# Two-layer relational graph attention with residual and layer normalisation

A Trainium2 kernel in Tile, and a series of changes to it. Each change is traced through the code, then its result is given.

The printed phases run under `with tc.manual_schedule():`, which keeps each engine's instructions in the order in which the code issues them. `phase1` multiplies node blocks by the first layer's weights into `tab1` while it gathers attention terms; `phase2` gathers `tab1` rows, sums them per block in PSUM and builds `tab2`. `phase3` gathers `tab2` rows, forms the softmax weights of up to 17 slots of 128 edges per block, sums them in `acc` and normalises the result. `phase2` and `phase3` key their block steps to slot numbers through `when`, so work on adjacent blocks is interleaved. Pool tags with a fixed `bufs` and tracked tile accesses order the engines against each other.

## The inputs

The reference program's inputs, by name, type and shape:

~~~text
x: float32 [3125, 768]
src: int32 [53125]
dst: int32 [53125]
edge_type_3: int32 [53125]
L0_gnn_W1: float32 [3, 768, 768]
L0_gnn_q1: float32 [768, 4]
L0_gnn_k1: float32 [768, 4]
L0_gnn_b1: float32 [768]
L0_gnn_W2: float32 [3, 768, 768]
L0_gnn_q2: float32 [768, 1]
L0_gnn_k2: float32 [768, 1]
L0_gnn_b2: float32 [768]
~~~

## The kernel

This version passes the check below. Parts that the changes do not touch are left out, as marked.

~~~python
from contextlib import ExitStack
import concourse.bass as bass
import concourse.tile as tile
from concourse import mybir
from concourse._compat import with_exitstack
from concourse.masks import make_identity
F32 = mybir.dt.float32
F32R = mybir.dt.float32r
F16 = mybir.dt.float16
BF = mybir.dt.bfloat16
I32 = mybir.dt.int32
AF = mybir.ActivationFunctionType
ALU = mybir.AluOpType
AX = mybir.AxisListType
ENG = mybir.EngineType
PSUM = bass.MemoryType.PSUM
DRAM = bass.MemoryType.DRAM
P = 128
NEG_SLOPE = 0.2
EPS = 1e-16
LN_EPS = 1e-5
BIG = float(2**100)
NOWHERE = 1 << 13
GRP = 8
def _index(ap):
    return bass.IndirectOffsetOnAxis(ap=ap, axis=0)
SL = 17
CAP = SL * P
SLF = 14
FRONT = 256
BACK = CAP + P + 256
WHOLE = (17, 25)
# ... lines 33 to 42 left out
):
    nc = tc.nc
    N, D = x.shape
    R = layers[0]["W"].shape[0]
    E = src.shape[0]
    NB = (N + P - 1) // P
    NP = NB * P
    DT = D // P
    HALF = D // 2
# ... lines 52 to 54 left out
    EP = 125
    ET = E // EP
    assert EP * ET == E and D % P == 0 and H1 == 4 and l2["H"] == 1 and R == 3
    RW = D + 4
    HW = RW // 2
    CW = F1 + 1
    LL = FRONT + E + BACK
    NK = (NB - 1) * SL + SLF
    V, S, G, T = nc.vector, nc.scalar, nc.gpsimd, nc.tensor
    OOB = float(1 << 20)
    dram = ctx.enter_context(tc.tile_pool(name="fdram", bufs=1, space=DRAM))
    keep = ctx.enter_context(tc.tile_pool(name="keep", bufs=1))
    first_rows = {0: 0, 1: 1, 2: 2}
    ed_d = dram.tile([4, LL], F32, name="ed_d")
    dr_d = dram.tile([1, LL], BF, name="dr_d")
    tab1 = dram.tile([NP * R, RW], F32, name="ftab1")
    tab2 = dram.tile([(N + P) * R, RW], F32, name="ftab2")
    kt1 = dram.tile([NP * R, 4], F32, name="kt1")
    xb_d = dram.tile([NP + P, D], F32, name="xb_d")
    q1_d = dram.tile([NP + P, H1 * R * 3], BF, name="q1_d")
    w2_d = dram.tile([R * DT * P, 2 * D], F32, name="w2_d")
    ident = keep.tile([P, P], F32, name="fident")
    make_identity(nc, ident)
    row = keep.tile([P, P], F32, name="frow")
    G.iota(row, pattern=[[1, P]], base=0, channel_multiplier=0, allow_small_or_imprecise_dtypes=True)
    col = keep.tile([P, 1], F32, name="fcol")
    G.iota(col, pattern=[[0, 1]], base=0, channel_multiplier=1, allow_small_or_imprecise_dtypes=True)
    rel3 = keep.tile([P, R, 3], F32, name="rel3")
    for r in range(R):
        V.memset(rel3[:, r, :], float(r))
    starts = keep.tile([1, 3, 32], I32, name="starts")
    V.memset(starts, 0)
    n_all = keep.tile([P, NB + 1], F32, name="n_all")
    V.memset(n_all, 0.0)
    s_all = keep.tile([P, NB + 1], F32, name="s_all")
    V.memset(s_all, 0.0)
    cols = keep.tile([P, NB + 1], F32, name="cols")
    V.tensor_copy(cols[:, 0:1], col)
    bad = keep.tile([1, 2], F32, name="bad")
    oidx = keep.tile([P, 1], I32, name="oidx")
    flag = keep.tile([1, 1], I32, name="flag")
    ridx = keep.tile([P, NB, SL], I32, name="ridx")
    rfirst = keep.tile([P, len(first_rows), SL], I32, name="rfirst")
    dl = keep.tile([P, NB, SL + 1], F32, name="fdl")
    rel = keep.tile([P, NB, SL], F32, name="rel")
    pall = keep.tile([P, NB, SL, H1], F32, name="pall")
    q2s = keep.tile([P, NB, R, 3], BF, name="q2s")
    wkq2 = keep.tile([P, R * DT, 2], F32, name="wkq2")
    def split3(to, q, work, shape):
        c = work.tile(shape, F32, name="c3", bufs=2)
        V.tensor_copy(to[0], q)
        V.tensor_sub(c, q, to[0])
        V.tensor_copy(to[1], c)
        c2 = work.tile(shape, F32, name="c3", bufs=2)
        V.tensor_sub(c2, c, to[1])
        V.tensor_copy(to[2], c2)
    class Buffers:
        def __init__(self):
            w = [("W", i) for i in range(R * DT)]
            self.waiting = w[:10] + [("x", 0)] + w[10:] + [("x", b) for b in range(1, NB)]
            self.spare = list(range(6))
            self.at = {}
        def __getitem__(self, key):
            t = share[self.at[key]]
            return t if key[0] == "row" else t[:, :D]
        def want(self, *key):
            self.waiting.insert(0, key)
            self.go()
        def free(self, *key):
            self.spare.append(self.at.pop(key))
            self.go()
# ... lines 126 to 137 left out
    def prepare(work, bank, wide, half):
        def tile_(dt):
            return work.tile([EP, ET], dt, name="e", bufs=6)
# ... lines 141 to 143 left out
        cnt = work.tile([EP, 2], F32, name="cnt")
        pad = work.tile([P, 4, BACK // P], F32, name="pad")
        padb = work.tile([P, BACK // P], BF, name="padb")
        front = work.tile([P, 4, FRONT // P], F32, name="front")
# ... lines 148 to 151 left out
        ones = work.tile([EP, 1], F32, name="ones")
        V.memset(ones, 1.0)
        yield
        def store(to, t):
            G.dma_start(to[FRONT:FRONT + E].rearrange("(p t) -> p t", p=EP), t)
        dB = tile_(F32)
# ... lines 158 to 202 left out
    def transposes(psum, blocks):
        pts = []
        for i in range(DT // 2):
            pt = psum.tile([P, 2, 2 * P], F32, name=f"pt{i}", bufs=2)
# ... lines 207 to 211 left out
    def split_parts(work, pts, w, name="t"):
        parts = []
        for i, pt in enumerate(pts):
            H, L = (work.tile([P, 2, w if name != "t" else 2 * P], F32R, name=f"{name}{s}{i}",
# ... lines 216 to 219 left out
        return parts
    def times(to, a, parts):
        w = to.shape[-1]
        n = 0
# ... lines 224 to 228 left out
    def weights_kq(buf, work, psum, bank, wk, kqs, wH, wL, nodes, more):
        kqr = work.tile([P, DT, 2, H1], F32, name="kqr", bufs=1)
# ... lines 231 to 248 left out
        def product(m, parts):
            r, t = divmod(2 * m, DT)
            pk = bank[:, :2 * P]
            times(pk, kqs, parts)
            sm = work.tile([P, 2 * P], F32, name="sm", bufs=2)
            S.copy(sm[:16], pk[:16, :2 * P])
            return r, t, sm
        def place(r, t, sm):
# ... lines 257 to 259 left out
            g = work.tile([P, 2, 16], F32, name="g16", bufs=2)
            V.tensor_copy(g, pb[:, :32].rearrange("p (c k) -> p c k", c=2))
            w = work.tile([P, 2, 8], F32, name="w8", bufs=2)
# ... lines 263 to 265 left out
        M = R * DT // 2
# ... lines 267 to 277 left out
    def nodes_kq(buf, pre, work, psum, bank, wk, kqs, wH, wL, qq, more, edges_ready):
        NCH = NB // 2 + 1
        def chunk(m):
            return (2 * m - 1, min(2, NB + 1 - 2 * m)) if m else (0, 1)
# ... lines 282 to 289 left out
        def product(m, parts):
            w = chunk(m)[1] * P
            pk = bank[:, :w]
            times(pk, wk, parts)
            sm = work.tile([P, 2 * P], F32, name="sm", bufs=2)
            S.copy(sm[:48, :w], pk[:48])
            return sm
        def place(m, sm):
            b, nb = chunk(m)
            pb = bank[:, 2 * P:]
            if m >= NCH - 2:
                pb = psum.tile([P, 2, 2 * P], F32, name="pt0", bufs=2)[:, 0, :]
            for c in range(nb):
                T.transpose(pb[:, c * 48:(c + 1) * 48], sm[:48, c * P:(c + 1) * P], ident[:48, :48])
            g = work.tile([P, 2, 48], F32, name="g48", bufs=2)
            S.copy(g[:, :nb], pb[:, :48 * nb].rearrange("p (c k) -> p c k", c=nb))
            kk = pre.tile([P, 2, R, H1], F32, name="kk", bufs=2)
# ... lines 307 to 314 left out
        def first(i):
# ... lines 316 to 319 left out
            if i == 0:
                po[g] = psum.tile([P, 512], F32, name="po", bufs=1)
# ... lines 322 to 340 left out
        def fill(n):
            for _, i in zip(range(n), left):
                first(i)
        def begin(m):
            if m in (-5, 0):
                got[len(got)] = turn(len(got))
            fill(early.get(m, 0))
# ... lines 348 to 362 left out
        yield
    def base(b):
        return SLF + (b - 1) * SL if b else 0
    def slots(b):
        return SL if b else SLF
    def slot(k):
        return divmod(k - SLF + SL, SL) if k >= SLF else (0, k)
    ends = {base(b) + slots(b) - 1 for b in range(NB)}
    regs = {}
    def gather_rows(to, tab, b, j):
        i = ridx[:, b]
        if b in first_rows:
            i = rfirst[:, first_rows[b]]
        return G.indirect_dma_start(out=to, out_offset=None, in_=tab, in_offset=_index(i[:, j:j + 1]),
                                    bounds_check=NP * R - 1, oob_is_err=False)
    def start(b, into):
        if b == 0:
            return 0
        if b not in into:
            into[b] = nc.sync.value_load(starts[0:1, 0, b:b + 1], min_val=0, max_val=E)
        return into[b]
    def nodes(b, t):
        if b == 0:
            return t[0:P]
        return t[bass.ds(nc.sync.value_load(starts[0:1, 1, b:b + 1], min_val=0, max_val=N), P)]
    def at(t, rw, off, ap, s):
        c = t[rw:rw + 1, bass.ds(s + (FRONT + off), 1)]
        return bass.AP(tensor=c.tensor, offset=c.offset, ap=ap)
    a_st = {}
    xs = {}
    def a_load(pre, b):
        s = a_st[b] = {}
        r0 = start(b, regs)
        s["T"] = pre.tile([3 * (SL + 1), P], F32, name="T", bufs=2)
        nc.sync.dma_start(s["T"], at(ed_d, 0, 0, [[LL, 3], [P, SL + 1], [1, P]], r0))
    def a_load2(work, b):
        s = a_st[b]
        r0 = start(b, regs)
        s["sT"] = work.tile([P, CAP], BF, name="sT", bufs=2)
        nc.sync.dma_start(s["sT"], at(dr_d, 0, 0, [[0, P], [1, CAP]], r0))
        s["q"] = work.tile([P, H1 * R * 3], BF, name="q1", bufs=2)
        nc.sync.dma_start(s["q"], nodes(b, q1_d))
    def x_load(pre, b):
        n = min(P, N - b * P)
        xs[b] = pre.tile([P, D], F32, name="xr", bufs=1)
        if n < P:
            V.memset(xs[b], 0.0)
        nc.sync.dma_start(xs[b][:n], x[b * P:b * P + n, :])
# ... lines 411 to 419 left out
    def phase1(pre, work, psum, wH, wL, qq):
        kts = [work.tile([P, SL, H1], F32, name=f"kt{i}", bufs=1) for i in range(3)]
        als = [work.tile([P, SL + 2, H1], F32, name=f"al{i}", bufs=1) for i in range(2)]
        for t in als + kts:
            V.memset(t, 0.0)
        rows = share[:3]
# ... lines 426 to 428 left out
        gathered = {}
        behind = mybir.DependencyInfo(mybir.DependencyClass.Sync, mybir.DependencyReason.DATA)
        def a_window(b):
            s = st[b]
            s["f"] = work.tile([H1 * SL, 3 * P + 1], F32, name="w", bufs=2)
            nc.sync.dma_start(s["f"], at(ed_d, 3, -P - 1, [[P, SL], [0, H1], [1, 3 * P + 1]], start(b, regs)))
        def a_index(b):
            s = st[b]
            pT = s["pi"] = psum.tile([P, 512], F32, name="pT", bufs=1)
            n = 3 * (SL + 1)
            T.transpose(pT[:, :n], s["T"], ident[:n, :n])
        def a_index2(b):
# ... lines 441 to 444 left out
            inv = work.tile([P, SL], F32, name="inv", bufs=2)
# ... lines 446 to 451 left out
            s["lim"] = work.tile([P, 1], F32, name="lim", bufs=2)
            V.tensor_scalar(s["lim"], n_all[:, b:b + 1], float(P), float(N), op0=ALU.add, op1=ALU.min)
        def a_next(b):
# ... lines 455 to 460 left out
            own = work.tile([P, 1], F32, name="own", bufs=2)
            V.tensor_sub(own, m, n)
            s["cnt"] = work.tile([P, 1], F32, name="cnt", bufs=2)
            junk = work.tile([P, SL], F32, name="inv", bufs=2)
            V.tensor_scalar(junk, dl[:, b, :SL], own, 0.0, op0=ALU.is_lt, op1=ALU.add, accum_out=s["cnt"])
        def a_next2(b):
# ... lines 467 to 473 left out
            low = work.tile([P, 1], I32, name="low", bufs=2)
# ... lines 475 to 477 left out
        def a_last():
            V.tensor_scalar(oidx, n_all[:, NB - 1:NB], col, None, op0=ALU.add)
            V.tensor_scalar(starts[0:1, 2, :NB], n_all[0:1, :NB], float(N - P), None, op0=ALU.min)
            more = work.tile([1, 2], F32, name="more", bufs=1)
# ... lines 482 to 485 left out
        def a_gather(b, j):
            gathered[b, j] = gather_rows(kts[b % 3][:, j, :], kt1, b, j).ins
        def a_q(b):
            s = st[b]
            V.tensor_scalar(s["sT"], s["sT"], cols[:, b:b + 1], None, op0=ALU.is_equal)
            s["oh"] = work.tile([P, SL, R * 3], F32, name="oh", bufs=2)
            V.tensor_tensor(s["oh"], rel[:, b, :, None].to_broadcast([P, SL, R * 3]),
                            rel3.rearrange("p r s -> p (r s)")[:, None, :].to_broadcast([P, SL, R * 3]),
                            op=ALU.is_equal)
        def a_q2(b):
            s = st[b]
            pq = psum.tile([P, 2, 512], F32, name="pq", bufs=1)
# ... lines 498 to 503 left out
        def a_q3(b):
# ... lines 505 to 508 left out
            tq = work.tile([P, SL, H1, R * 3], F32, name="tq", bufs=1)
# ... lines 510 to 514 left out
            s["qe"] = work.tile([P, SL, H1], F32, name="qe", bufs=2)
            V.tensor_reduce(s["qe"], tq, AX.X, ALU.add)
        def a_alpha(b):
            s = st[b]
            a = work.tile([P, SL, H1], F32, name="a", bufs=2)
            V.tensor_add(a, s["qe"], kts[b % 3])
            s["al"] = als[b % 2]
            V.scalar_tensor_tensor(s["al"][:, 1:SL + 1, :], a, NEG_SLOPE, a, op0=ALU.mult, op1=ALU.max)
        def a_max(b):
            s = st[b]
            pa = psum.tile([P, 512], F32, name="pa", bufs=1)
            for c in range(3):
                T.transpose(pa[:H1 * SL, c * P:(c + 1) * P],
                            s["al"].rearrange("p j h -> p (j h)")[:, c * H1:(c + SL) * H1], ident)
            s["pa"] = pa
        def a_scan(b):
            s = st[b]
            pa, f = s["pa"], s["f"]
            F, B = (share[i][:H1 * SL, b % 2 * HW:b % 2 * HW + n] for i, n in ((7, 3 * P), (8, 2 * P)))
# ... lines 534 to 536 left out
            s["e"] = work.tile([H1 * SL, P], F32, name="e", bufs=2)
            V.tensor_sub(s["e"], pa[:H1 * SL, P:2 * P], B[:, :P])
            S.activation(s["e"], s["e"], AF.Exp)
        def a_back(b):
            s = st[b]
            T.transpose(s["pa"][:, 3 * P:3 * P + H1 * SL], s["e"], ident[:H1 * SL, :H1 * SL])
        def a_put(b):
            V.tensor_copy(pall[:, b].rearrange("p j h -> p (j h)"), st.pop(b)["pa"][:, 3 * P:3 * P + H1 * SL])
# ... lines 545 to 548 left out
        def d_turn(b):
            xr = xs.pop(b)
            xt[b] = work.tile([P, 2, DT, P], F32R, **spare.get(b, dict(name="xT", bufs=2)))
            pt = psum.tile([P, 2, 512], F32, name="px", bufs=1)
            for t in range(DT):
                T.transpose(pt[:, t // 3, (t % 3) * P:(t % 3 + 1) * P], xr[:, t * P:(t + 1) * P], ident)
            p3 = pt[:, :, :3 * P]
            st["x", b] = xr, p3
        def d_split(b):
            xr, p3 = st.pop(("x", b))
            xT = xt[b].rearrange("p s (c t) n -> p s c (t n)", c=2)
            S.copy(xT[:, 0], p3)
            V.tensor_sub(xT[:, 1], p3, xT[:, 0].bitcast(F32))
            xb = share[4][:, :D]
            V.tensor_add(xb, xr, b2r)
            nc.sync.dma_start(xb_d[b * P:(b + 1) * P, :], xb)
        def d_group(n, b, r, c):
            g, k = divmod(n, 6)
            po = psum.tile([P, 512], F32, name="po", bufs=2)
            xT = xt[b]
            n = 0
            for t in range(DT):
                i = r * DT + t
                sl = slice(c * HALF, (c + 1) * HALF)
                for s, w in ((0, wH), (0, wL), (1, wH)):
                    m = T.matmul(po[:, :HALF], xT[:, s, t, :], w[:, i, sl], start=(n == 0), stop=(n == 3 * DT - 1))
                    if n % 6 == 0:
                        tc.add_manual_dep(m.ins, gathered[g, (3 * k + n // 6) * slots(g) // 18].name, behind,
                                          reason="an even load")
                    n += 1
            st["po", b, r, c] = po
        n_rows = []
        def d_row(b, r, c):
            po = st.pop(("po", b, r, c))
            if c == 0:
                n_rows.append(b)
            o = rows[len(n_rows) % 3]
            to = o.rearrange("p (h f) -> p h f", h=H1)[:, 2 * c:2 * c + 2, :F1]
            S.copy(to, po[:, :HALF].rearrange("p (h f) -> p h f", h=2))
            if c == 1:
                nc.sync.dma_start(
                    tab1[b * P * R:(b + 1) * P * R, :].rearrange("(p r) f -> p r f", r=R)[:, r, :], o)
                if b == 1:
                    nc.sync.dma_start(tab2[N * R:, :].rearrange("(p r) f -> p r f", r=R)[:, r, :], o)
        w2 = {}
        kq2 = work.tile([P, 2, D], F32, name="kq2", bufs=1)
        def w_load(i):
            if i == 0:
                for s, name in ((0, "k"), (1, "q")):
                    nc.sync.dma_start(kq2[:, s, :], l2[name].rearrange("f h -> h f").to_broadcast([P, D]))
            r, t = divmod(i, DT)
            w2[i] = share[3][:, :D]
            nc.sync.dma_start(w2[i], l2["W"][r, t * P:(t + 1) * P, :])
        def w_split(i):
            w = w2.pop(i)
            hl = work.tile([P, 2, D], F32R, name="w2hl", bufs=1)
            S.copy(hl[:, 0, :], w)
            V.tensor_sub(hl[:, 1, :], w, hl[:, 0, :].bitcast(F32))
            for s in range(2):
                j = work.tile([P, D], BF, name="w2j", bufs=1)
                V.scalar_tensor_tensor(j, w, 1.0, kq2[:, s, :], op0=ALU.mult, op1=ALU.mult,
                                       accum_out=wkq2[:, i, s:s + 1])
            nc.sync.dma_start(w2_d[i * P:(i + 1) * P, :].rearrange("p (s f) -> p s f", s=2), hl.bitcast(F32))
# ... lines 612 to 618 left out
        q1s = work.tile([P, NB, H1 * R, 3], BF, name="q1s", bufs=1)
        split3([q1s[:, :, :, i] for i in range(3)], qq.rearrange("p b h r -> p b (h r)"), work, [P, NB, H1 * R])
        nc.sync.dma_start(q1_d[:NP, :].rearrange("(b p) k -> p b k", p=P), q1s.rearrange("p b k s -> p b (k s)"))
        nc.sync.dma_start(q1_d[NP:, :], als[0].rearrange("p j h -> p (j h)")[:, :H1 * R * 3 // 2].bitcast(BF))
        d_turn(1)
# ... lines 624 to 627 left out
        def a_gathers(b):
            for j in range(slots(b)):
                a_gather(b, j)
        def a_loads(b):
            a_load(pre, b)
        def a_loads2(b):
            a_load2(work, b)
        def x_next(b):
            x_load(pre, b)
        GB = NB - 4
# ... lines 638 to 655 left out
        for n in range(max(ev) + 1):
# ... lines 657 to 679 left out
            if n < len(groups):
                d_group(n, *groups[n])
            if 0 < n <= len(groups):
                d_row(*groups[n - 1])
    def phase2(work, psum, wH, wL):
        bias1 = work.tile([P, D], F32, name="fbias1", bufs=1)
# ... lines 686 to 688 left out
        NG = len(gs)
        rows = [work.tile([P, RW], F32, name=f"r2_{i}", bufs=1) for i in range(3)]
# ... lines 691 to 697 left out
        def gather(k):
            b, j = slot(k)
            gather_rows(gs[k % NG], tab1, b, j)
        def whole(k):
            return k < 8 and k % 2 == 1
        def high(k):
            b, j = slot(k)
            g = gs[k % NG]
            if whole(k):
                sel = work.tile([P, H1, P], F32, name="L", bufs=3)
# ... lines 708 to 712 left out
            H = work.tile([P, RW], F32R, name="H", bufs=4)
# ... lines 714 to 716 left out
            sel = work.tile([P, P], F32R, name="sel", bufs=4)
            (V if k % 3 == 0 else G).tensor_scalar(sel, row, dl[:, b, j:j + 1], None, op0=ALU.is_equal)
            st[k] = [sel, H]
        def low(k):
            if whole(k):
                return
            b, j = slot(k)
            g = gs[k % NG]
            H = st[k][1]
            L = work.tile([P, RW], F32R, name="L", bufs=3)
            for h in range(H1):
                c = slice(h * CW, (h + 1) * CW)
                V.scalar_tensor_tensor(L[:, c], g[:, c], pall[:, b, j, h:h + 1], H[:, c].bitcast(F32),
                                       op0=ALU.mult, op1=ALU.subtract)
            st[k].append(L)
        def sums(k):
            b, j = slot(k)
            if j == 0:
                blk[b] = {"acc": psum.tile([P, 2, 512], F32, name="acc", bufs=2)}
# ... lines 736 to 748 left out
        def e_y(b):
            s = blk[b]
            acc = s["acc"][:, :, :HW].rearrange("p c (h f) -> p c h f", h=2)
            rz = work.tile([P, 2, 2], F32, name="rz", bufs=2)
            V.tensor_scalar(rz, acc[:, :, :, F1], EPS, None, op0=ALU.add)
            V.reciprocal(rz, rz)
            y = s["y"] = work.tile([P, D], F32, name="y", bufs=1)
# ... lines 756 to 759 left out
        def e_x(b):
            s = blk[b]
            s["ey"] = work.tile([P, D], F32, name="ey", bufs=1)
            S.activation(s["ey"], s["y"], AF.Exp)
        def e_h(b):
            s = blk[b]
            V.tensor_scalar(s["ey"], s["ey"], 1.0, -1.0, op0=ALU.min, op1=ALU.add)
            V.scalar_tensor_tensor(s["ey"], s["y"], 0.0, s["ey"], op0=ALU.max, op1=ALU.add)
        def e_t(b):
            s = blk[b]
            pt = psum.tile([P, 2, 512], F32, name="pt", bufs=1)
            s["hT"] = work.tile([P, 2, DT, P], F32R, name="hT", bufs=2)
            for t in range(DT):
                T.transpose(pt[:, t // 3, (t % 3) * P:(t % 3 + 1) * P], s["ey"][:, t * P:(t + 1) * P], ident)
            s["pt"] = pt
        def e_s(b):
            s = blk[b]
            p3 = s["pt"][:, :, :3 * P]
            hT = s["hT"].rearrange("p s (c t) n -> p s c (t n)", c=2)
            S.copy(hT[:, 0], p3)
        def e_s2(b):
            s = blk[b]
            p3 = s["pt"][:, :, :3 * P]
            hT = s["hT"].rearrange("p s (c t) n -> p s c (t n)", c=2)
            V.tensor_sub(hT[:, 1], p3, hT[:, 0].bitcast(F32))
        def d_part(b, r, c, i):
            s = blk[b]
            if i == 0:
                s["po", r, c] = psum.tile([P, 512], F32, name="po", bufs=2)
# ... lines 789 to 795 left out
        def d_row(b, r, c):
            s = blk[b]
            wd = HW if c == 0 else HALF
            po = s["po", r, c]
            o = s["o"] = rows[(b * R + r) % 3] if c == 0 else s["o"]
            S.copy(o[:, c * HW:c * HW + wd], po[:, :wd])
            if c == 0:
                if r == 0:
                    s["q"] = work.tile([P, R], F32, name="q2", bufs=2)
                V.tensor_copy(s["q"][:, r:r + 1], po[:, HALF + 1:HW])
            else:
                nc.sync.dma_start(nodes(b, tab2.rearrange("(n r) f -> n r f", r=R))[:, r, :], o)
        def d_q(b):
            split3([q2s[:, b, :, i] for i in range(3)], blk[b]["q"], work, [P, R])
        ev = {}
        def when(k, f, *a):
            ev.setdefault(k, []).append((f, a))
        LAG = 8
        first = SLF + LAG - 1
        for d, f in ((0, e_h), (1, e_t), (1, e_s), (1, e_s2)):
            when(first + d, f, order[0])
        for i, b in enumerate(order):
            e = SLF + i * SL + LAG
            if i > 0:
                for d, f in ((0, e_y), (1, e_x), (2, e_h), (3, e_t), (4, e_s), (4, e_s2)):
                    when(e + d, f, b)
            e += 6
            for m in range(6 * R):
                rc = divmod(m // 3, 2)
                k = e + m * SL // (6 * R) if i else first + 2 + m * (SL + 6) // (6 * R)
                when(k, d_part, b, *rc, m % 3)
                if m % 3 == 2:
                    when(k + 1, d_row, b, *rc)
            when(e + 2 + SL, d_q, b)
        for k in range(max(ev) + 1):
            if k < NK:
                gather(k)
# ... lines 833 to 848 left out
    def x_load3(b):
        nc.sync.dma_start(xbs[b % len(xbs)], nodes(b, xb_d))
    def phase3(work, psum):
        for i in range(2):
            xbs.append(work.tile([P, D], F32, name=f"xb3_{i}", bufs=1))
            x_load3(len(xbs) - 1)
        NG = 36
        gs = work.tile([P, NG, RW], F32, name="G", bufs=1)
        als = [work.tile([P, SL + 2], F32, name=f"al2_{i}", bufs=1) for i in range(2)]
# ... lines 858 to 860 left out
        st = {}
        whole_dep = mybir.DependencyInfo(mybir.DependencyClass.Sync, mybir.DependencyReason.DATA)
        stored = []
        one = work.tile([1, P], BF, name="one", bufs=1)
        V.memset(one, 1.0)
        def gather(k):
            b, j = slot(k)
            gather_rows(gs[:, k % NG, :], tab2, b, j)
        def a_load(b):
            s = blk[b] = {}
            r0 = start(b, regs)
            s["f"] = work.tile([SL, 3 * P + 1], F32, name="f", bufs=2)
            nc.sync.dma_start(s["f"], at(ed_d, 3, -P - 1, [[P, SL], [1, 3 * P + 1]], r0))
            s["d"] = work.tile([1, CAP], BF, name="d", bufs=2)
            nc.sync.dma_start(s["d"], at(dr_d, 0, 0, [[CAP, 1], [1, CAP]], r0))
        def a_spread(b, i):
            s = blk[b]
            if i == 0:
                s["sT"] = work.tile([P, CAP], BF, name="sT", bufs=1)
            n = min(4, SL - 4 * i) * P
            bc = psum.tile([P, 512], F32, name="bc", bufs=2)
            T.matmul(bc[:, :n], one, s["d"][:, 4 * i * P:4 * i * P + n], start=True, stop=True)
            s["bc", i] = bc, n
        def a_spread2(b, i):
            s = blk[b]
            bc, n = s["bc", i]
            S.copy(s["sT"][:, 4 * i * P:4 * i * P + n], bc[:, :n])
        def a_q(b):
            s = blk[b]
            V.tensor_scalar(s["sT"], s["sT"], cols[:, b:b + 1], None, op0=ALU.is_equal)
            s["oh"] = work.tile([P, SL, R * 3], F32, name="oh", bufs=2)
            V.tensor_tensor(s["oh"], rel[:, b, :, None].to_broadcast([P, SL, R * 3]),
                            rel3.rearrange("p r s -> p (r s)")[:, None, :].to_broadcast([P, SL, R * 3]),
                            op=ALU.is_equal)
        def a_q2(b):
            s = blk[b]
            nq = R * 3
            pq = s["pq"] = psum.tile([P, 512], F32, name="pq", bufs=1)
# ... lines 899 to 901 left out
        def a_q3(b):
            s = blk[b]
            oh = s["oh"]
            V.tensor_mul(oh, oh, s["pq"][:, :SL * R * 3].rearrange("p (j k) -> p j k", j=SL))
            s["qe"] = work.tile([P, SL], F32, name="qe", bufs=2)
            V.tensor_reduce(s["qe"], oh, AX.X, ALU.add)
        def a_alpha(b):
            s = blk[b]
            a = work.tile([P, SL], F32, name="a", bufs=2)
# ... lines 911 to 920 left out
        def a_turn(b):
            pa = blk[b]["pa"] = psum.tile([P, 512], F32, name="pa", bufs=1)
            for c in range(3):
                T.transpose(pa[:SL, c * P:(c + 1) * P], als[b % 2][:, c:c + SL], ident)
        def a_scan(b):
            s = blk[b]
            pa, f = s["pa"], s["f"]
            F = work.tile([SL, 3 * P], F32, name="F", bufs=1)
            V.tensor_tensor_scan(F, f[:, 0:3 * P], pa[:SL, :3 * P], -3e38, op0=ALU.add, op1=ALU.max)
            B = work.tile([SL, 2 * P], F32, name="B", bufs=1)
            V.tensor_tensor_scan(B[:, ::-1], f[:, P + 1:3 * P + 1][:, ::-1], F[:, P:3 * P][:, ::-1], -3e38,
                                 op0=ALU.add, op1=ALU.max)
            s["e"] = work.tile([SL, P], F32, name="e", bufs=2)
            V.tensor_sub(s["e"], pa[:SL, P:2 * P], B[:, :P])
        def a_exp(b):
            e = blk[b]["e"]
            S.activation(e, e, AF.Exp)
        def a_back(b):
            s = blk[b]
            T.transpose(s["pa"][:, 3 * P:3 * P + SL], s["e"], ident[:SL, :SL])
        def a_put(b):
            s = blk[b]
            s["p"] = work.tile([P, SL], F32, name="p2", bufs=3)
            V.tensor_copy(s["p"], s["pa"][:, 3 * P:3 * P + SL])
            s["np"] = work.tile([P, SL], F32, name="np2", bufs=3)
            V.tensor_scalar(s["np"], s["pa"][:, 3 * P:3 * P + SL], -1.0, None, op0=ALU.mult)
        def whole(k):
            return k % 3 == 0 if late(k) else k * WHOLE[0] % WHOLE[1] < WHOLE[0]
        def late(k):
            return k >= NK - SL
        def high(k):
# ... lines 952 to 954 left out
            if whole(k):
                sel = work.tile([P, P], F32, name="selp", bufs=4)
                S.activation(sel, row, AF.Abs, bias=dl[:, b, j:j + 1], scale=-1.0)
                S.activation(sel, sel, AF.Relu, bias=p, scale=blk[b]["np"][:, j:j + 1])
                st[k] = [sel, g]
                return
            H = work.tile([P, RW], F32R, name="H", bufs=4)
            S.activation(H, g, AF.Copy, scale=p)
            sel = work.tile([P, P], F32R, name="sel", bufs=4)
            (G if late(k) else V).tensor_scalar(sel, row, dl[:, b, j:j + 1], None, op0=ALU.is_equal)
            st[k] = [sel, H]
        def low(k):
            if whole(k):
                return
            b, j = slot(k)
            g = gs[:, k % NG, :]
            L = work.tile([P, RW], F32R, name="L", bufs=3)
            V.scalar_tensor_tensor(L, g, blk[b]["p"][:, j:j + 1], st[k][1].bitcast(F32), op0=ALU.mult, op1=ALU.subtract)
            st[k].append(L)
        def sums(k):
            b, j = slot(k)
            sel, *parts = st.pop(k)
            if j == 0:
                blk[b]["acc"] = psum.tile([P, 2, 512], F32, name="acc", bufs=2)
# ... lines 979 to 983 left out
        def e_y(b):
            s = blk[b]
            acc = s["acc"]
            rz = work.tile([P, 1], F32, name="rz", bufs=2)
# ... lines 988 to 992 left out
        def e_n(b):
            s = blk[b]
            y = s["y"]
            stats = work.tile([P, 2, V.BN_STATS_DIM], F32, name="stats", bufs=2)
            for c in range(2):
                V.bn_stats(stats[:, c, :], y[:, c * HALF:(c + 1) * HALF])
            s["mv"] = work.tile([P, V.BN_AGGR_DIM], F32, name="mv", bufs=2)
            V.bn_aggr(s["mv"], stats)
            s["sd"] = work.tile([P, 1], F32, name="sd", bufs=2)
            V.tensor_scalar(s["sd"], s["mv"][:, 1:2], LN_EPS, None, op0=ALU.add)
        def e_sd(b):
            sd = blk[b]["sd"]
            S.activation(sd, sd, AF.Sqrt)
        def e_low(b):
            s = blk[b]
            sd = s["sd"]
            V.reciprocal(sd, sd)
            s["low"] = work.tile([P, 1], F32, name="low", bufs=2)
            V.scalar_tensor_tensor(s["low"], s["mv"][:, 0:1], -1.0, sd, op0=ALU.mult, op1=ALU.mult)
        def e_out(b):
# ... lines 1013 to 1023 left out
            if b > 0:
                tc.add_manual_dep(i.ins, stored[-1].name, whole_dep, reason="the next group's rows go over this one's")
            stored.append(i.ins)
        ev = {}
        def when(k, f, *a):
            ev.setdefault(k, []).append((f, a))
        LAG = SL + 11
        for b in range(NB):
            when(max(base(b) - 12, 0), a_load, b)
            for i in range(5):
                when(max(base(b) - 4, 2) + 2 * i, a_spread, b, i)
                when(max(base(b) - 4, 2) + 1 + 2 * i, a_spread2, b, i)
            for d, f in ((10, a_q), (11, a_q2), (12, a_q3)):
                when(max(base(b) - 4, 2) + d, f, b)
            e = base(b) + slots(b)
            for d, f in ((2, a_alpha), (3, a_turn), (4, a_scan), (5, a_exp), (6, a_back), (7, a_put)):
                when(e + d, f, b)
            if b + len(xbs) < NB:
                when(e + LAG + 20, x_load3, b + len(xbs))
            for d, f in ((1, e_y), (2, e_n), (5, e_sd), (6, e_low), (8, e_out)):
                when(e + LAG + d, f, b)
# ... lines 1045 to 1055 left out
    with tc.manual_schedule():
        with tc.tile_pool(name="share", bufs=1) as pool:
            share = [pool.tile([P, RW], F32, name=f"share{i}") for i in range(9)]
            two = pall.rearrange("p b j h -> p (b j h)")
            xbs = [t[:, :D] for t in share] + [two[:, i * D:(i + 1) * D] for i in range(2)]
            with tc.tile_pool(name="wbuf", bufs=1) as wbuf:
                wH = wbuf.tile([P, R * DT, D + 2], F32R, name="wH")
                wL = wbuf.tile([P, R * DT, D + 2], F32R, name="wL")
                with tc.tile_pool(name="pre", bufs=1) as pre:
                    qq = pre.tile([P, NB, H1, R], F32, name="qq")
                    with tc.tile_pool(name="work0", bufs=1) as work, tc.tile_pool(
                        name="psum0", bufs=1, space=PSUM
                    ) as psum:
                        bank = psum.tile([P, 512], F32, name="bank")
                        bits = prepare(work, bank, share[8], share[6].bitcast(BF))
                        def more(n):
                            for _ in range(n):
                                next(bits, None)
                        buf = Buffers()
                        more(1)
                        wk, kqs = (work.tile([P, DT, P], F32R, name=n) for n in ("wk", "kqs"))
                        def edges_ready():
                            more(100)
                            a_load(pre, 0)
# ... lines 1080 to 1082 left out
                    with tc.tile_pool(name="work1", bufs=1) as work, tc.tile_pool(
# ... lines 1084 to 1086 left out
                with tc.tile_pool(name="work2", bufs=1) as work, tc.tile_pool(name="psum2", bufs=1, space=PSUM) as psum:
                    phase2(work, psum, wH, wL)
            with tc.tile_pool(name="work3", bufs=1) as work, tc.tile_pool(name="psum3", bufs=1, space=PSUM) as psum:
# ... lines 1090 to 1101 left out
):
    nc = tc.nc
    N, D = x.shape
    R = layers[0]["W"].shape[0]
    E = src.shape[0]
    NB = (N + P - 1) // P
    NP = NB * P
    DT = D // P
    HALF = D // 2
    EP = 125
    ET = E // EP
    assert EP * ET == E and D % P == 0
    NS = (E + NB * P) // P + 1
    NSP = (NS + GRP - 1) // GRP * GRP
    GG, GJ = 17, 25
    assert GG * GJ == ET
    dram = ctx.enter_context(tc.tile_pool(name="dram", bufs=1, space=DRAM))
    const = ctx.enter_context(tc.tile_pool(name="const", bufs=1))
    wpool = ctx.enter_context(tc.tile_pool(name="wpool", bufs=1))
    ident = const.tile([P, P], F32, name="ident")
    make_identity(nc, ident)
    ident16 = const.tile([P, P], BF, name="ident16")
    nc.vector.tensor_copy(ident16, ident)
    row = const.tile([P, P], F32, name="row")
    nc.gpsimd.iota(row, pattern=[[1, P]], base=0, channel_multiplier=0,
                   allow_small_or_imprecise_dtypes=True)
    col = const.tile([P, 1], F32, name="col")
    nc.gpsimd.iota(col, pattern=[[0, 1]], base=0, channel_multiplier=1,
                   allow_small_or_imprecise_dtypes=True)
    rec = const.tile([P, NS, 4], I32, name="rec")
    dl = const.tile([P, NS], F32, name="dl")
    first = const.tile([P, NS], F32, name="first")
    dest = const.tile([P, NS], I32, name="dest")
    rec_d = dram.tile([P * NS, 4], I32, name="rec_d")
    drow_d = dram.tile([NSP, P], BF, name="drow_d")
    def load_weights(ly):
        H = ly["H"]
        w = wpool.tile([P, DT, R, 2, HALF + 4], F32, name="w")
        kq = wpool.tile([P, DT, 2, H], F32, name="kq")
# ... lines 1141 to 1149 left out
    def attention_weights(ly, w, kq, work, psum):
        H = ly["H"]
        for r in range(R):
            for t in range(DT):
                wT = work.tile([P, DT, P], F32, name="wT")
                for g in range(2):
                    pt = psum.tile([P, 512], F32, name="pt")
# ... lines 1157 to 1159 left out
                pk = psum.tile([P, 512], F32, name="po", bufs=4)
# ... lines 1161 to 1164 left out
    def table_rows(ly, work):
        H = ly["H"]
        F = D // H
        rows = [work.tile([P, D + 2 * H], F32, name=f"row{i}", bufs=1) for i in range(3)]
        for t in rows:
            nc.vector.memset(t[:, 0:H * (F + 1)].rearrange("p (h f) -> p h f", h=H)[:, :, F:F + 1], 1.0)
        return rows
    def dense(ly, block, w, rows, tab, qtab, work, psum, before=None):
        H = ly["H"]
        F = D // H
        CW = HALF + H
        RW = D + 2 * H
        HC = max(H // 2, 1)
        n_rows = 0
        ahead = []
        for b in range(NB):
# ... lines 1181 to 1184 left out
            xT = work.tile([P, DT, P], F32, name="xT", bufs=2)
            for g in range(2):
                pt = psum.tile([P, 512], F32, name="pt")
# ... lines 1188 to 1190 left out
            qt = work.tile([P, R, 4], F32, name="qt", bufs=2)
            for r in range(R):
                o = rows[n_rows % 3]
                n_rows += 1
                for c in range(2):
                    po = psum.tile([P, 512], F32, name="po", bufs=4)
# ... lines 1197 to 1213 left out
    def count_edges(prep):
        srci = prep.tile([EP, ET], I32, name="srci")
        dsti = prep.tile([EP, ET], I32, name="dsti")
        eti = prep.tile([EP, ET], I32, name="eti")
        for t, a in ((dsti, dst), (srci, src), (eti, etype)):
            nc.scalar.dma_start(t, a.rearrange("(p t) -> p t", p=EP))
        pad = prep.tile([P, NS, 4], I32, name="pad")
# ... lines 1221 to 1224 left out
        blk = prep.tile([EP, ET], I32, name="blk")
        nc.vector.tensor_single_scalar(blk, dsti, 7, op=ALU.logical_shift_right)
        erec = prep.tile([EP, ET, 4], I32, name="erec")
# ... lines 1228 to 1231 left out
        oh = prep.tile([EP, NB, ET], BF, name="oh")
        nc.vector.tensor_tensor(oh, blk[:, None, :].to_broadcast([EP, NB, ET]),
                                row[:EP, :NB, None].to_broadcast([EP, NB, ET]), op=ALU.is_equal)
        s = prep.tile([EP, NB, ET], F32, name="s")
# ... lines 1236 to 1242 left out
        cnt = prep.tile([EP, NB], F16, name="cnt")
        nc.vector.tensor_copy(cnt, s[:, :, ET - 1])
        below = prep.tile([EP, EP], F16, name="below")
        nc.vector.tensor_scalar(below, row[:EP, :EP], col[:EP], None, op0=ALU.is_gt)
        ones = prep.tile([EP, P], F16, name="ones")
        nc.vector.memset(ones, 1.0)
        return dict(erec=erec, oh=oh, s=s, cnt=cnt, below=below, ones=ones)
    def place_edges(prep, psum, erec, oh, s, cnt, below, ones):
        pc = psum.tile([P, 2, 64], F32, name="pc", bufs=1)
        nc.tensor.matmul(pc[:, 0, :NB], ones, cnt, start=True, stop=True)
        nc.tensor.matmul(pc[:EP, 1, :NB], below, cnt, start=True, stop=True)
        ni = prep.tile([P, NB], I32, name="ni")
        nc.vector.tensor_scalar(ni, pc[:, 0, :NB], float(P - 1), None, op0=ALU.add)
        nc.vector.tensor_single_scalar(ni, ni, 7, op=ALU.logical_shift_right)
        nf = prep.tile([P, NB], F32, name="nf")
        nc.vector.tensor_scalar(nf, ni, 1.0, None, op0=ALU.max)
        start = prep.tile([P, NB + 1], F32, name="start")
# ... lines 1260 to 1262 left out
        base = prep.tile([EP, NB], F32, name="base")
# ... lines 1264 to 1267 left out
        place = prep.tile([EP, ET], F32, name="place")
        nc.vector.tensor_reduce(place, s.rearrange("p b t -> p t b"), AX.X, ALU.add)
        pi = prep.tile([EP, ET], I32, name="pi")
        nc.vector.tensor_copy(pi, place)
        lo = prep.tile([EP, ET], I32, name="lo")
        hi = prep.tile([EP, ET], I32, name="hi")
        nc.vector.tensor_single_scalar(lo, pi, P - 1, op=ALU.bitwise_and)
        nc.vector.tensor_single_scalar(hi, pi, 7, op=ALU.logical_shift_right)
        to = prep.tile([EP, ET], I32, name="to")
# ... lines 1277 to 1284 left out
        ks = prep.tile([P, NS], F32, name="ks")
        nc.gpsimd.iota(ks, pattern=[[1, NS]], base=0, channel_multiplier=0,
                       allow_small_or_imprecise_dtypes=True)
        ks1 = prep.tile([P, NS], F32, name="ks1")
        nc.vector.tensor_scalar(ks1, ks, 1.0, None, op0=ALU.add)
        sb = prep.tile([P, NS], F32, name="sb")
        last = prep.tile([P, NS], F32, name="last")
# ... lines 1292 to 1304 left out
    def read_slots(prep, psum, scattered):
        i = nc.gpsimd.dma_start(rec, rec_d.rearrange("(p k) c -> p k c", k=NS))
        whole = mybir.DependencyInfo(mybir.DependencyClass.Sync, mybir.DependencyReason.DATA)
        for j in scattered:
            tc.add_manual_dep(i.ins, j.name, whole, reason="every record is in place")
        nc.vector.tensor_copy(dl, rec[:, :, 2])
        for k0 in range(0, NSP, P):
            n = min(P, NSP - k0)
            m = min(n, NS - k0)
            pd = psum.tile([P, P], F32, name="pd", bufs=1)
            nc.tensor.transpose(pd[:m, :], dl[:, k0:k0 + m], ident)
            dr = prep.tile([P, P], BF, name="dr", bufs=2)
# ... lines 1317 to 1320 left out
    def edges(ly, tab, qtab, agg, work, psum):
        H = ly["H"]
        F = D // H
        RW = D + 2 * H
        AW = D + H if H > 1 else RW
        m_old = work.tile([P, H], F32, name="m", bufs=6)
        nc.vector.memset(m_old, 0.0)
        acc = work.tile([P, AW], F32, name="acc", bufs=5)
# ... lines 1329 to 1331 left out
        def load(k):
            if k % GRP == 0:
                st["drow"] = work.tile([P, GRP, P], BF, name="drow", bufs=3)
                nc.sync.dma_start(st["drow"], drow_d[k:k + GRP, :][None, :, :].to_broadcast([P, GRP, P]))
            g = work.tile([P, RW], F32, name="g", bufs=11)
            nc.gpsimd.indirect_dma_start(out=g, out_offset=None, in_=tab, in_offset=_index(rec[:, k, 0:1]))
            q = work.tile([P, 4], F32, name="q", bufs=5)
            nc.gpsimd.indirect_dma_start(out=q, out_offset=None, in_=qtab, in_offset=_index(rec[:, k, 1:2]))
            st[k] = {"g": g, "q": q, "drow": st["drow"][:, k % GRP, :]}
        def scores(k):
            s = st[k]
            al = work.tile([P, H], F32, name="al", bufs=7)
            nc.vector.tensor_add(al, s["g"][:, RW - H:RW], s["q"][:, :H])
            nc.vector.scalar_tensor_tensor(al, al, NEG_SLOPE, al, op0=ALU.mult, op1=ALU.max)
            sT = work.tile([P, P], F32, name="sT", bufs=6)
            nc.vector.tensor_scalar(sT, s["drow"], col, None, op0=ALU.is_equal)
            pen = work.tile([P, P], BF, name="pen", bufs=4)
            nc.vector.tensor_scalar(pen, s["drow"], col, -BIG, op0=ALU.not_equal, op1=ALU.mult)
            sel = work.tile([P, P], F32, name="sel", bufs=7)
            nc.vector.tensor_scalar(sel, row, dl[:, k:k + 1], None, op0=ALU.is_equal)
            s.update(al=al, sT=sT, pen=pen, sel=sel)
        def by_node(k):
            s = st[k]
            pa = psum.tile([P, H, P], F32, name="pa", bufs=2)
# ... lines 1356 to 1361 left out
        def maxima(k):
            s = st[k]
            tm = work.tile([P, H], F32, name="tm", bufs=2)
            nc.vector.tensor_reduce(tm, s["pa"], AX.X, ALU.max)
            m = work.tile([P, H], F32, name="m", bufs=6)
            f = first[:, k:k + 1]
            nc.vector.scalar_tensor_tensor(m, state["m"], f, tm, op0=ALU.add, op1=ALU.max)
            fall = work.tile([P, H], F32, name="fall", bufs=3)
            nc.vector.scalar_tensor_tensor(fall, state["m"], f, m, op0=ALU.add, op1=ALU.subtract)
            sc = work.tile([P, H], F32, name="sc", bufs=6)
# ... lines 1372 to 1374 left out
        def by_edge(k):
            s = st[k]
            pm = psum.tile([P, H], F32, name="pm", bufs=2)
            nc.tensor.matmul(pm, s["sT"], s["m"], start=True, stop=True)
            s.update(pm=pm)
        def weights(k):
            s = st[k]
            ex = work.tile([P, H], F32, name="ex", bufs=3)
            nc.vector.tensor_sub(ex, s["al"], s["pm"])
            p = work.tile([P, H], F32, name="p", bufs=3)
            nc.scalar.activation(p, ex, AF.Exp)
            sw = work.tile([P, H, P], F32, name="sw", bufs=3)
# ... lines 1387 to 1389 left out
        def sums(k):
            s = st[k]
            po = psum.tile([P, 2, 512], F32, name="po", bufs=2)
# ... lines 1393 to 1405 left out
        def gather_up(k):
            s = st[k]
            acc = work.tile([P, AW], F32, name="acc", bufs=5)
# ... lines 1409 to 1421 left out
        def store(k):
            i = nc.gpsimd.indirect_dma_start(out=agg, out_offset=_index(dest[:, k:k + 1]), in_=st.pop(k)["acc"],
                                             in_offset=None, bounds_check=NP - 1, oob_is_err=False)
            if k < NS - stages[-1][1]:
                tc.declare_no_dep(i.ins, group=ly["name"], reason="each block is stored once")
            tc.add_to_no_dep_group(ly["name"], i.ins)
# ... lines 1428 to 1434 left out
    def per_node(ly, n, a, plus, work):
        H = ly["H"]
        F = D // H
        rz = work.tile([P, H], F32, name="rz", bufs=3)
# ... lines 1439 to 1441 left out
        y = work.tile([P, D], F32, name="y", bufs=3)
# ... lines 1443 to 1447 left out
    def spread_bias(ly, work):
        b = work.tile([P, D], F32, name="bias", bufs=1)
        nc.scalar.dma_start(b, ly["b"][None, :].to_broadcast([P, D]))
        return b
    l1, l2 = layers
    def tables(n, ly):
        RW = D + 2 * ly["H"]
        AW = D + ly["H"] if ly["H"] > 1 else RW
        return (dram.tile([R * NP, RW], F32, name=f"tab{n}"), dram.tile([R * NP, 4], F32, name=f"qtab{n}"),
                dram.tile([NP, AW], F32, name=f"agg{n}"))
# ... lines 1458 to 1460 left out
    with tc.tile_pool(name="prep", bufs=1) as prep, tc.tile_pool(name="dwork", bufs=2) as work, tc.tile_pool(
        name="dpsum", bufs=2, space=PSUM
    ) as psum:
        tail = prep.tile([P, D], F32, name="tail")
        nc.vector.memset(tail, 0.0)
        def x_block(b):
            n = min(P, N - b * P)
            t = work.tile([P, D], F32, name="xb", bufs=4) if n == P else tail
            nc.sync.dma_start(t[:n], x[b * P:b * P + n, :])
            return t
# ... lines 1471 to 1478 left out
    with tc.tile_pool(name="ework", bufs=2) as work, tc.tile_pool(name="epsum", bufs=2, space=PSUM) as psum:
        w2, kq2 = load_weights(l2)
        edges(l1, tab1, qtab1, agg1, work, psum)
    with tc.tile_pool(name="dwork2", bufs=2) as work, tc.tile_pool(name="dpsum2", bufs=2, space=PSUM) as psum:
        bias1 = spread_bias(l1, work)
        def h_block(b):
            n = min(P, N - b * P)
            a = work.tile([P, agg1.shape[1]], F32, name="a", bufs=3)
            nc.sync.dma_start(a[:n], agg1[b * P:b * P + n, :])
            y = per_node(l1, n, a, bias1, work)
            low = work.tile([P, D], F32, name="low", bufs=2)
# ... lines 1490 to 1492 left out
            h = work.tile([P, D], F32, name="h", bufs=4)
# ... lines 1494 to 1499 left out
    with tc.tile_pool(name="ework2", bufs=2) as work, tc.tile_pool(name="epsum2", bufs=2, space=PSUM) as psum:
        edges(l2, tab2, qtab2, agg2, work, psum)
    with tc.tile_pool(name="fwork", bufs=3) as work:
        bias2 = spread_bias(l2, work)
        for b in range(NB):
            n = min(P, N - b * P)
            a = work.tile([P, agg2.shape[1]], F32, name="a")
            nc.sync.dma_start(a[:n], agg2[b * P:b * P + n, :])
            xb = work.tile([P, D], F32, name="xr")
# ... lines 1509 to 1511 left out
            stats = work.tile([P, 2, nc.vector.BN_STATS_DIM], F32, name="stats")
            for c in range(2):
                nc.vector.bn_stats(stats[:n, c, :], y[:n, c * HALF:(c + 1) * HALF])
            mv = work.tile([P, nc.vector.BN_AGGR_DIM], F32, name="mv")
            nc.vector.bn_aggr(mv[:n], stats[:n])
            sd = work.tile([P, 1], F32, name="sd")
# ... lines 1518 to 1520 left out
            low = work.tile([P, 1], F32, name="low")
            nc.vector.scalar_tensor_tensor(low[:n], mv[:n, 0:1], -1.0, sd[:n], op0=ALU.mult, op1=ALU.mult)
            o = work.tile([P, D], F32, name="o")
            nc.scalar.activation(o[:n], y[:n], AF.Identity, bias=low[:n], scale=sd[:n])
            nc.scalar.dma_start(out[b * P:b * P + n, :], o[:n])
_INS = ["x", "src", "dst", "edge_type_3"] + [f"L0_gnn_{n}{i}" for i in (1, 2) for n in ("W", "q", "k", "b")]
def kernel(**inputs):
# ... lines 1528 to 1534 left out
    for name in _INS:
        a = _np.ascontiguousarray(inputs[name])
        arrays[f"in_{name}_dram"] = a
        args[name] = nc.dram_tensor(f"in_{name}_dram", a.shape, _mybir.dt.from_np(a.dtype), kind="ExternalInput").ap()
    o = nc.dram_tensor("out_0_dram", tuple(inputs["x"].shape), F32, kind="ExternalOutput").ap()
# ... lines 1540 to 1555 left out
~~~

## The check

Each version is built for the chip and then run in the instruction-level simulator with its race detector on. The run must end, and the outputs must be finite and agree with the reference within bounds. A version can fail by a data race (a PSUM bank conflict among them), a semaphore race, a deadlock, NaN or inf, wrong values, a read of memory that it has not written, or a refusal by the build. The simulator fills memory that was never written with NaN and refuses most reads of bytes that still belong to an earlier tile. Tile gives a tile its slot at its first write; tiles of one tag take their slots in the order in which the code first writes them, while other ready work may be reordered; a deadlock over slots is found when the kernel is built.

## Change 1, to the kernel above

~~~diff
--- before.py
+++ after.py
@@ -29,7 +29,7 @@
 SLF = 14
 FRONT = 256
 BACK = CAP + P + 256
-WHOLE = (17, 25)
+WHOLE = (19, 25)
 @with_exitstack
 def kernel_body(
     ctx: ExitStack,
@@ -863,6 +863,8 @@
         stored = []
         one = work.tile([1, P], BF, name="one", bufs=1)
         V.memset(one, 1.0)
+        cols_p = psum.tile([P, 512], F32, name="cols_p", bufs=1)[:, :P]
+        V.tensor_copy(cols_p, row)
         def gather(k):
             b, j = slot(k)
             gather_rows(gs[:, k % NG, :], tab2, b, j)
@@ -878,16 +880,15 @@
             if i == 0:
                 s["sT"] = work.tile([P, CAP], BF, name="sT", bufs=1)
             n = min(4, SL - 4 * i) * P
-            bc = psum.tile([P, 512], F32, name="bc", bufs=2)
+            bc = psum.tile([P, 512], F32, name="bc", bufs=1)
             T.matmul(bc[:, :n], one, s["d"][:, 4 * i * P:4 * i * P + n], start=True, stop=True)
             s["bc", i] = bc, n
         def a_spread2(b, i):
             s = blk[b]
             bc, n = s["bc", i]
-            S.copy(s["sT"][:, 4 * i * P:4 * i * P + n], bc[:, :n])
+            V.tensor_scalar(s["sT"][:, 4 * i * P:4 * i * P + n], bc[:, :n], cols[:, b:b + 1], None, op0=ALU.is_equal)
         def a_q(b):
             s = blk[b]
-            V.tensor_scalar(s["sT"], s["sT"], cols[:, b:b + 1], None, op0=ALU.is_equal)
             s["oh"] = work.tile([P, SL, R * 3], F32, name="oh", bufs=2)
             V.tensor_tensor(s["oh"], rel[:, b, :, None].to_broadcast([P, SL, R * 3]),
                             rel3.rearrange("p r s -> p (r s)")[:, None, :].to_broadcast([P, SL, R * 3]),
@@ -961,7 +962,10 @@
             H = work.tile([P, RW], F32R, name="H", bufs=4)
             S.activation(H, g, AF.Copy, scale=p)
             sel = work.tile([P, P], F32R, name="sel", bufs=4)
-            (G if late(k) else V).tensor_scalar(sel, row, dl[:, b, j:j + 1], None, op0=ALU.is_equal)
+            if late(k):
+                G.tensor_scalar(sel, row, dl[:, b, j:j + 1], None, op0=ALU.is_equal)
+            else:
+                V.tensor_scalar(sel, cols_p, dl[:, b, j:j + 1], None, op0=ALU.is_equal)
             st[k] = [sel, H]
         def low(k):
             if whole(k):
~~~

The change raises WHOLE to (19, 25), gives bc one buffer, moves the is_equal from a_q into a_spread2 on the vector engine, and reads row from a PSUM copy, cols_p. Two things are to be checked: whether the waits for bc and the single sT slot form no cycle between adjacent blocks, and whether all of sT is compared with the right cols before a_q2 reads it.

`a_spread` starts at `max(base(b) - 4, 2)`: step 2 for block 0 and step 10 for block 1, since `base(1)` is 14. Block 1 fills its first `bc` at step 10, compares it in `a_spread2` at step 11 and fills its second `bc` at step 12. Block 0's `a_q2` comes at step 13. It turns `sT`, with nodes on partitions, into `pq`, with edges on partitions, so it is tensor-engine work behind the step 12 matmul, and the Trainium skill's TensorE page says matmuls start in program order.

That matmul waits for the only `bc`, held by block 1's first tile. The `V.tensor_scalar` that would free it must first write block 1's `sT`. The one `sT` slot belongs to block 0 until its `a_q2` has read it, and `a_q2` stands behind the waiting matmul. The circle is closed.

The comparison itself is complete: chunks of four times 512 and once 128 columns make `CAP` = 2176, each against `cols[:, b:b + 1]`, and block 0's last is at step 11.

Verdict: it deadlocks.

Result: the version deadlocked.

~~~text
DeadlockException: Deadlock detected!
Tile f_21364 (needed by I-21365, InstDMACopy from kernel.py::875) is waiting for a slot of tag 'f' (without tag= or offset=, a tile's tag is its name) of pool 'work3' (bufs=2); all of that tag's slots are held by f_21229, f_21242.
Tile bc_21295 (needed by I-21296, InstMatmult from kernel.py::884) is waiting for a slot of tag 'bc' (without tag= or offset=, a tile's tag is its name) of pool 'psum3' (bufs=1); all of that tag's slots are held by bc_21283.
Tile sT_21282 (needed by I-21289, InstTensorScalarPtr from kernel.py::889) is waiting for a slot of tag 'sT' (without tag= or offset=, a tile's tag is its name) of pool 'work3' (bufs=1); all of that tag's slots are held by sT_21239.
If the tiles on a line above must be live at the same time, raise bufs= for their tag or give some of them another tag.
[cut]
~~~

## Change 2, to the kernel above

~~~diff
--- before.py
+++ after.py
@@ -571,10 +571,7 @@
                 i = r * DT + t
                 sl = slice(c * HALF, (c + 1) * HALF)
                 for s, w in ((0, wH), (0, wL), (1, wH)):
-                    m = T.matmul(po[:, :HALF], xT[:, s, t, :], w[:, i, sl], start=(n == 0), stop=(n == 3 * DT - 1))
-                    if n % 6 == 0:
-                        tc.add_manual_dep(m.ins, gathered[g, (3 * k + n // 6) * slots(g) // 18].name, behind,
-                                          reason="an even load")
+                    T.matmul(po[:, :HALF], xT[:, s, t, :], w[:, i, sl], start=(n == 0), stop=(n == 3 * DT - 1))
                     n += 1
             st["po", b, r, c] = po
         n_rows = []
~~~

The change drops the manual dependencies that tied matmuls in d_group to gathers recorded in gathered, and leaves the matmuls otherwise as they were. Two things are to be checked: whether each gather into kts is still ordered against the a_alpha reads before and after it, and whether d_row overwrites a tile of rows only after its store to tab1 has read it.

`a_gather` writes `kts[b % 3][:, j, :]` by an indirect DMA, and `a_alpha` reads all of it in `V.tensor_add(a, s["qe"], kts[b % 3])`. Both accesses name the same tile, so the read waits for the gathers issued before it to complete, and a later gather into that tile waits for the read. The removed edge, `tc.add_manual_dep(m.ins, ...)`, made a matmul wait for a gather. That matmul reads `xT` and `w` and writes `po`; it touches no `kts` tile, so neither of the two waits came from it, and both remain.

`rows` is `share[:3]`, and `len(n_rows) % 3` moves on once per (b, r) pair, at `c == 0`. `S.copy(to, ...)` fills the tile; at `c == 1` the DMA to `tab1`, and for `b == 1` the one to `tab2`, read it. The next copy into that tile comes three pairs later and waits for those reads as a tracked write after read. Matmuls that now start earlier are held by `po`, `bufs=2`: group n needs the bank of group n - 2, whose `d_row` is issued at step n - 1. No row is overwritten before its store.

Verdict: it passes the check.

Result: the version passed the check.

## Change 3, to the kernel above

~~~diff
--- before.py
+++ after.py
@@ -29,7 +29,7 @@
 SLF = 14
 FRONT = 256
 BACK = CAP + P + 256
-WHOLE = (17, 25)
+WHOLE = (19, 25)
 @with_exitstack
 def kernel_body(
     ctx: ExitStack,
@@ -863,6 +863,8 @@
         stored = []
         one = work.tile([1, P], BF, name="one", bufs=1)
         V.memset(one, 1.0)
+        cols_p = psum.tile([P, 512], F32, name="cols_p", bufs=1)[:, :P]
+        V.tensor_copy(cols_p, row)
         def gather(k):
             b, j = slot(k)
             gather_rows(gs[:, k % NG, :], tab2, b, j)
@@ -878,7 +880,7 @@
             if i == 0:
                 s["sT"] = work.tile([P, CAP], BF, name="sT", bufs=1)
             n = min(4, SL - 4 * i) * P
-            bc = psum.tile([P, 512], F32, name="bc", bufs=2)
+            bc = psum.tile([P, 512], F32, name="bc", bufs=1)
             T.matmul(bc[:, :n], one, s["d"][:, 4 * i * P:4 * i * P + n], start=True, stop=True)
             s["bc", i] = bc, n
         def a_spread2(b, i):
@@ -961,7 +963,10 @@
             H = work.tile([P, RW], F32R, name="H", bufs=4)
             S.activation(H, g, AF.Copy, scale=p)
             sel = work.tile([P, P], F32R, name="sel", bufs=4)
-            (G if late(k) else V).tensor_scalar(sel, row, dl[:, b, j:j + 1], None, op0=ALU.is_equal)
+            if late(k):
+                G.tensor_scalar(sel, row, dl[:, b, j:j + 1], None, op0=ALU.is_equal)
+            else:
+                V.tensor_scalar(sel, cols_p, dl[:, b, j:j + 1], None, op0=ALU.is_equal)
             st[k] = [sel, H]
         def low(k):
             if whole(k):
~~~

The change raises WHOLE to (19, 25), gives bc one buffer instead of two, and has the vector engine build sel from cols_p, a PSUM copy of row. Two things are to be checked: whether the waits for bc and the single sT slot form no cycle between adjacent blocks, and whether cols_p fits the PSUM banks and keeps row's values until its last read.

Block 0 runs `a_spread` at steps 2, 4, 6, 8 and 10, `a_q` at 12 and `a_q2` at 13. Block 1 starts at `base(1) - 4` = 10: matmul at 10, `S.copy` at 11, second matmul at 12. With `bufs=1`, block 1's first `bc` takes the slot once block 0's last copy has read it. The matmul at step 12 then needs that slot again. It is freed by the `S.copy` of `a_spread2(1, 0)`, which is the first write to block 1's `sT`. Tag `sT` has one slot, and block 0 keeps it until `a_q2(0)` has read it. `a_q2` carries node partitions over to the edge partitions of `pq`, which is tensor-engine work, and on that engine it stands behind the step 12 matmul. Matmul, copy and `a_q2` each wait for the next, and `a_q2` for the matmul.

The second place holds. `cols_p` takes one bank, `bc` one, `pq` one, `pa` one and the two `acc` four: eight, the number that the PSUM page of the Trainium skill gives. Its tag has one tile, written once from `row`, so its values stay.

Verdict: it deadlocks.

Result: the version deadlocked.

~~~text
DeadlockException: Deadlock detected!
Tile f_21365 (needed by I-21366, InstDMACopy from kernel.py::875) is waiting for a slot of tag 'f' (without tag= or offset=, a tile's tag is its name) of pool 'work3' (bufs=2); all of that tag's slots are held by f_21229, f_21242.
Tile bc_21296 (needed by I-21297, InstMatmult from kernel.py::884) is waiting for a slot of tag 'bc' (without tag= or offset=, a tile's tag is its name) of pool 'psum3' (bufs=1); all of that tag's slots are held by bc_21283.
Tile sT_21282 (needed by I-21289, InstTensorCopy from kernel.py::889) is waiting for a slot of tag 'sT' (without tag= or offset=, a tile's tag is its name) of pool 'work3' (bufs=1); all of that tag's slots are held by sT_21239.
If the tiles on a line above must be live at the same time, raise bufs= for their tag or give some of them another tag.
[cut]
~~~

## Change 4, to the kernel above

~~~diff
--- before.py
+++ after.py
@@ -29,7 +29,7 @@
 SLF = 14
 FRONT = 256
 BACK = CAP + P + 256
-WHOLE = (17, 25)
+WHOLE = (19, 25)
 @with_exitstack
 def kernel_body(
     ctx: ExitStack,
@@ -878,7 +878,7 @@
             if i == 0:
                 s["sT"] = work.tile([P, CAP], BF, name="sT", bufs=1)
             n = min(4, SL - 4 * i) * P
-            bc = psum.tile([P, 512], F32, name="bc", bufs=2)
+            bc = psum.tile([P, 512], F32, name="bc", bufs=1)
             T.matmul(bc[:, :n], one, s["d"][:, 4 * i * P:4 * i * P + n], start=True, stop=True)
             s["bc", i] = bc, n
         def a_spread2(b, i):
~~~

The change raises WHOLE from (17, 25) to (19, 25) and gives the PSUM tile bc in phase3's a_spread one buffer instead of two. Two things are to be checked: whether the four selp buffers suffice for the longer runs of whole slots until sums releases them, and whether the waits for bc and the single sT slot form no cycle where adjacent blocks' a_spread steps overlap.

Before the `late(k)` slots, `k * 19 % 25 < 19` gives whole runs of at most three, and one of four in every 25, as at k = 22 to 25, with residues 18, 12, 6 and 0. Tag `selp` has four slots, so no run there needs a fifth. `high` also needs `np`, which block 0's `a_put` makes at step 14 + 7 = 21, so no `selp` exists before then.

Block 0 spreads at steps 2 to 10 and reads `sT` in `a_q2` at 13; block 1 spreads from `base(1) - 4` = 10. At step 12 the matmul of `a_spread(1, 1)` needs the only `bc`, held by `a_spread(1, 0)`. The `S.copy` of `a_spread2(1, 0)`, step 11, would free it but must write block 1's `sT`, whose single slot block 0 holds until `a_q2(0)`. `a_q2` contracts the node partitions of `sT` into `pq` on the tensor engine, behind the step 12 matmul. Each waits for the next. `a_turn(0)`, step 17, is stuck behind them too, so `a_scan(0)` never releases `f`, and `a_load(2)` at step 19 finds both `f` slots taken.

Verdict: it deadlocks.

Result: the version deadlocked.

~~~text
DeadlockException: Deadlock detected!
Tile f_21363 (needed by I-21364, InstDMACopy from kernel.py::873) is waiting for a slot of tag 'f' (without tag= or offset=, a tile's tag is its name) of pool 'work3' (bufs=2); all of that tag's slots are held by f_21227, f_21240.
Tile bc_21294 (needed by I-21295, InstMatmult from kernel.py::882) is waiting for a slot of tag 'bc' (without tag= or offset=, a tile's tag is its name) of pool 'psum3' (bufs=1); all of that tag's slots are held by bc_21281.
Tile sT_21280 (needed by I-21287, InstTensorCopy from kernel.py::887) is waiting for a slot of tag 'sT' (without tag= or offset=, a tile's tag is its name) of pool 'work3' (bufs=1); all of that tag's slots are held by sT_21237.
If the tiles on a line above must be live at the same time, raise bufs= for their tag or give some of them another tag.
[cut]
~~~
